# Step 0 start-up reworked: three-part first load, split row loads for steps 1 to 4, column 0 built by mirroring the summed row, and column sums seeded by the scalar engine

A Trainium2 kernel in raw Bass, reviewed for correctness before it was run.

## The reference

~~~python
import numpy as np
import jax
import jax.numpy as jnp
def _softmax(x, axis=-1):
    return jax.nn.softmax(x, axis=axis)
def _gelu(x):
    return jax.nn.gelu(x, approximate=True)
def _silu(x):
    return jax.nn.silu(x)
def _sigmoid(x):
    return jax.nn.sigmoid(x)
def _layernorm(x, axis=-1, eps=1e-05):
    m = jnp.mean(x, axis=axis, keepdims=True)
    v = jnp.var(x, axis=axis, keepdims=True)
    return (x - m) / jnp.sqrt(v + eps)
def _scatter_add(tgt, idx, src, axis=0):
    return tgt.at[idx].add(src)
def _segment_sum(src, seg, n):
    return jax.ops.segment_sum(src, seg, n)
kernel_name = 'mk_adj_resnorm_d1_adj_r2_fb550d'
def setup_inputs(seed: int=0):
    np.random.seed(seed)
    _w = jnp.asarray
    def _rec_inputs():
        import jax
        import jax.numpy as jnp
        _gk = jax.random.key(seed)
        x = 7.22e-05 + 1 * jax.random.normal(jax.random.fold_in(_gk, 1), (2048, 512), jnp.float32)
        _w = (1.0 + jnp.arange(2048, dtype=jnp.float32)) ** (-0.5)
        _w = _w / _w.mean()
        _pij = jnp.clip(0.000976562 * _w[:, None] * _w[None, :], 0.0, 1.0)
        _a = jax.random.uniform(jax.random.fold_in(_gk, 2), (2048, 2048)) < _pij
        _a = jnp.logical_or(_a, jnp.swapaxes(_a, -1, -2))
        _a = jnp.logical_or(_a, jnp.eye(2048, dtype=bool))
        _af = _a.astype(jnp.float32)
        _d = jnp.maximum(_af.sum(-1), 1.0) ** (-0.5)
        _af = _af * _d[..., :, None] * _d[..., None, :]
        adj = _af
        return (x, adj)
    x, adj = _rec_inputs()
    def _L0_gnn_setup():
        import jax, jax.numpy as jnp
        import numpy as np
        N = 4096
        D = 512
        def adjacent_mat(adj):
            adj = adj + jnp.eye(adj.shape[0], dtype=adj.dtype)
            deg = jnp.sum(adj, axis=1)
            dinv = jnp.where(deg > 0, deg ** (-0.5), 0.0).astype(adj.dtype)
            return dinv[:, None] * adj * dinv[None, :]
        key = jax.random.key(seed)
        k1, k2 = jax.random.split(key)
        x = jax.random.normal(k1, (N, D), dtype=jnp.float32)
        Coefficient2 = 1e-08 * jnp.ones((N, N), dtype=jnp.float32)
        A = jax.random.uniform(k2, (N, N), dtype=jnp.float32)
        return {'x': x, 'Coefficient2': Coefficient2, 'A': A}
    _L0_gnn_all = _L0_gnn_setup()
    _L0_gnn_in = {k: v for k, v in _L0_gnn_all.items() if k in ()}
    del _L0_gnn_all
    return {'x': x, 'adj': adj}
def reference(x, adj):
    import jax
    import jax.numpy as jnp
    def _L0_gnn_ref(x, Coefficient2, A):
        import jax, jax.numpy as jnp
        import numpy as np
        N = 4096
        D = 512
        def adjacent_mat(adj):
            adj = adj + jnp.eye(adj.shape[0], dtype=adj.dtype)
            deg = jnp.sum(adj, axis=1)
            dinv = jnp.where(deg > 0, deg ** (-0.5), 0.0).astype(adj.dtype)
            return dinv[:, None] * adj * dinv[None, :]
        A_c = jax.lax.stop_gradient(A)
        adj = adjacent_mat((A_c + A_c.T) * 0.5)
        y = Coefficient2 @ adj
        y = y @ x
        return y
    x = _layernorm(x + _L0_gnn_ref(x, adj, adj), axis=-1)
    return x
_drawn_inputs = setup_inputs
def setup_inputs(seed=0):
    import zlib
    import numpy as np
    out = dict(_drawn_inputs(seed))
    spreads = {}
    factors = {}
    for name, (base, spread) in spreads.items():
        noise = np.random.default_rng([zlib.crc32(name.encode()), seed]).standard_normal(out[name].shape)
        drawn = base * np.exp(spread * noise) if base else spread * noise
        out[name] = jnp.asarray(drawn.astype(out[name].dtype))
    for name, factor in factors.items():
        out[name] = (out[name] * factor).astype(out[name].dtype)
    return out
~~~

## The kernel before

This version passed the check below.

~~~python
def build(nc, x, adj, out):
    from contextlib import ExitStack
    import concourse.bass as bass
    from concourse import mybir
    F32, F32R = mybir.dt.float32, mybir.dt.float32r
    ALU = mybir.AluOpType
    ACT = mybir.ActivationFunctionType
    AXIS = mybir.AxisListType
    P = 128
    N, D = x.shape
    NB = N // P
    G = 4
    NR = NB - G
    CB = 4
    NC = NB // CB
    S = 32
    NS = P // S
    SLOTS = 6
    KEPT = 4
    HALVED = 5
    F = 4
    PANEL = NB * P * F
    LOT = G * P * F
    EPS = 1e-5
    TINY = 1e-30
    REST = [3, 2, 1] + list(range(NR - 1, G - 1, -1))
    MADE = list(range(NR, NB)) + [0] + REST
    GROUPS = [3, 0, 2, 1]
    a_rows = adj.rearrange("(b p) (n c) -> b p n c", p=P, c=P)
    a_cols = adj.rearrange("(k p) (m c) -> m p k c", p=P, c=P)
    a_strips = adj.rearrange("(m q u) (g s c) -> m s q u g c", u=NS, q=S, s=NS, c=P)
    x_rows = x.rearrange("(b p) d -> b p d", p=P)
    out_rows = out.rearrange("(b p) d -> b p d", p=P)
    ctx = ExitStack()
    with ctx:
        place = [1152]
        def at(name, shape, dt, offset):
            return nc.alloc_sbuf_tensor_at(name, shape, dt, offset=offset)
        def room(size):
            offset = place[0]
            place[0] += -(-size // 32) * 32
            return offset
        def sb(name, shape, dt):
            size = F
            for n in shape[1:]:
                size *= n
            return at(name, shape, dt, room(size))
        def sem(name):
            return ctx.enter_context(nc.semaphore(name))
        u_hi = sb("u_hi", [P, NB, D], F32R)
        u_lo_at = room(NB * D * F)
        u_lo = at("u_lo", [P, NB, D], F32R, u_lo_at)
        u_x = at("u_x", [P, NB, D], F32, u_lo_at)
        store_at = room((NR - 1) * PANEL)
        store = at("store", [P, NB, NR - 1, P], F32, store_at)
        store_lo = at("store_lo", [P, NB, NR - 1, P], F32R, store_at)
        w_hi_at = room(2 * PANEL)
        w_hi = at("w_hi", [P, 2, NB, P], F32R, w_hi_at)
        early_at = place[0]
        col_slots = [sb(f"col_slot{j}", [P, NB - 2 - j, P], F32) for j in range(3)]
        c0_at = room(PANEL)
        c0 = at("c0", [P, NB, P], F32, c0_at)
        c0_lo = at("c0_lo", [P, NB, P], F32R, c0_at)
        col_acc = sb("col_acc", [P, NB - 1, P], F32)
        lots_at = room(KEPT * 2 * LOT)
        lots_s, lots_r = [[at(f"lots_{name}{j}", [P, n, 2, G, P], dt, where) for j, (n, where) in
                           enumerate(((KEPT, lots_at), (SLOTS - KEPT, w_hi_at + PANEL)))]
                          for name, dt in (("s", F32), ("r", F32R))]
        w_next = at("w_next", [P, NB, P], F32R, early_at)
        x_res = at("x_res", [P, 2, D], F32, early_at)
        y_out = at("y_out", [P, 2, D], F32, early_at + 2 * D * F)
        z3_at = early_at + PANEL
        z0_at = z3_at + 2 * CB * D * F
        z_raw_at = z0_at + 2 * CB * D * F
        z_raw = at("z_raw", [P, 2, 2, D], F32R, z_raw_at)
        assert z_raw_at + 2 * 2 * D * F <= place[0]
        def panel(p, of=store):
            return of[:, :, p - 1]
        z_early = {g: at(f"z{g}", [P, 2, CB, D], F32R, where) for g, where in ((3, z3_at), (0, z0_at))}
        z_panels = {2: 2, 1: 10}
        strips = [panel(p).rearrange("p (u g) c -> p u g c", u=NS) for p in (1, 9)]
        turned = [panel(p) for p in (8, 7)]
        w2_lo = [panel(p, store_lo) for p in (6, 5)]
        def z_tile(g, h, t):
            if g in z_early:
                return z_early[g][:, h, t]
            k, p = 4 * t + 2 * h, z_panels[g]
            return store_lo[:, k:k + 2, p - 1:p + 1].rearrange("p k m c -> p k (m c)")
        def z_strip(g, part, t):
            if g in z_early:
                return z_early[g][part:part + S, :, t]
            p = z_panels[g]
            return store_lo[part:part + S, 4 * t:4 * t + 4, p - 1:p + 1].rearrange("p k m c -> p k (m c)")
        ident = sb("ident", [P, P], F32)
        ident2 = sb("ident2", [P, P], F32)
        ones = sb("ones", [P, 1], F32)
        mhalf = sb("mhalf", [P, 1], F32)
        part_sum = sb("part_sum", [P, NB, 5], F32)
        row_sum = sb("row_sum", [P, NB], F32)
        deg = sb("deg", [P, NB], F32)
        deg_pos = sb("deg_pos", [P, NB], F32)
        deg_safe = sb("deg_safe", [P, NB], F32)
        deg_pow = sb("deg_pow", [P, NB], F32)
        dinv = sb("dinv", [P, NB], F32)
        dinv_half = sb("dinv_half", [P, NB], F32)
        stats = sb("stats", [P, 2, 6], F32)
        mean_var = sb("mean_var", [P, 2, 2], F32)
        var_eps = sb("var_eps", [P, 2], F32)
        rstd = sb("rstd", [P, 2], F32)
        ps = ctx.enter_context(nc.psum_tensor("ps", [P, 8, CB * P], F32))
        acc_last = [ps[:, m] for m in range(G)]
        acc_first = ps[:, G]
        idle = ps[:, G + 1, 0:P]
        csum = ps[:, G + 1]
        tp = [ps[:, n].rearrange("p (b c) -> p b c", c=P) for n in (G + 2, G + 3)]
        parked = [ps[:, m].rearrange("p (b c) -> p b c", c=P) for m in range(G)]
        acc_rest = [ps[:, G + 3], csum, ps[:, G + 2], ps[:, 0]]
        acc2 = [ps[:, 1], ps[:, 2]]
        s_const = sem("constants_made")
        s_ident = sem("ident_made")
        s_in = [sem(f"step_loaded{k}") for k in range(NB)]
        s_half = [sem(f"step_half_loaded{k}") for k in range(1, HALVED)]
        s_in0 = [sem(f"step0_half_loaded{h}") for h in range(2)]
        s_x = [sem(f"x_loaded{k}") for k in range(NB)]
        s_tc = sem("cols_transposed")
        s_add = sem("row_chunk_added")
        s_c0 = sem("col0_chunk_added")
        s_d0 = sem("col0_diag_added")
        s_diag = sem("store_diag_added")
        s_diagl = sem("lot_diag_added")
        s_tm = sem("row_mirrored_in_psum")
        s_mir = sem("mirror_stored")
        s_mhi = sem("corner_hi_ready")
        s_mlo = sem("corner_lo_ready")
        s_near = sem("next_col_acc_made")
        s_ca = sem("last_col_acc_made")
        s_cb = sem("col_acc_made")
        s_ones = sem("col_sum_in_psum")
        s_rsum = sem("row_summed")
        s_deg = sem("deg_made")
        s_safe = sem("deg_safe_made")
        s_pos = sem("deg_pos_made")
        s_pow = sem("deg_pow_made")
        s_dinv = sem("dinv_made")
        s_dhalf = sem("dinv_half_made")
        s_uh = sem("u_hi_ready")
        s_ul = sem("u_lo_ready")
        s_whi = sem("lot_hi_ready")
        s_wlo = sem("lot_lo_ready")
        s_p0hi = sem("panel0_hi_ready")
        s_p0lo = sem("panel0_lo_ready")
        s_prod = sem("step_multiplied")
        s_hi = sem("rest_hi_ready")
        s_lo = sem("rest_lo_ready")
        s_mm = sem("rest_panel_done")
        s_zh = sem("z_hi_ready")
        s_zl = sem("z_lo_ready")
        s_zstrip = [sem(f"z_in_strips{j}") for j in range(2)]
        s_row2 = [sem(f"strips_loaded{j}") for j in range(2)]
        s_at = sem("strips_turned")
        s_hi2 = sem("hi2_ready")
        s_lo2 = sem("lo2_ready")
        s_mm2 = sem("panel2_done")
        s_xres = [sem(f"xres_loaded{j}") for j in range(2)]
        s_res = sem("residual_added")
        s_stat = sem("stats_made")
        s_var = sem("var_made")
        s_veps = sem("var_eps_made")
        s_rstd = sem("rstd_made")
        s_y = sem("y_normalised")
        s_out = [sem(f"out_stored{j}") for j in range(2)]
        block = ctx.enter_context(nc.Block())
        def slot_of(k):
            return KEPT + k if k < SLOTS - KEPT else k % KEPT
        def lot(k, lots, part):
            j = slot_of(k)
            return lots[0][:, j, part] if j < KEPT else lots[1][:, j - KEPT, part]
        def lot_sum(k):
            return lot(k, lots_s, 0)
        def lot_lo(k):
            return lot(k, lots_r, 0)
        def lot_hi(k):
            return lot(k, lots_r, 1)
        def row(k, b0, b1):
            if b1 == 1:
                return c0[:, 0:1]
            if b0 >= NR:
                return lot_sum(k)[:, b0 - NR:b1 - NR]
            return store[:, k, b0 - 1:b1 - 1]
        def col(k, b0, b1):
            return c0[:, b0:b1] if k == 0 else col_slots[(k - 1) % 3][:, b0 - k - 1:b1 - k - 1]
        def chunks_of(k):
            if k == 0:
                return [(0, 1), (1, 5), (5, 9), (9, NR), (NR, NB)]
            return [(b, min(b + CB, NR)) for b in range(k, NR, CB)] + [(max(k, NR), NB)]
        def chunk_at(k):
            return sum(len(chunks_of(j)) for j in range(k))
        def mirrors_of(k):
            parts = [(i, max(b0, k + 1), b1) for i, (b0, b1) in enumerate(chunks_of(k)) if b1 > k + 1]
            return parts[-1:] + parts[:-1]
        def mirror_at(k):
            return sum(len(mirrors_of(j)) for j in range(1, min(k, NR)))
        MIRRORS = mirror_at(NR)
        FIRST = chunks_of(0)[1:]
        FIRST = [(0, FIRST[0][1])] + FIRST[1:]
        def first_group(k):
            return next(n for n, (b0, b1) in enumerate(FIRST) if b0 <= k < b1)
        def near_chunk(k):
            return chunk_at(k) + next(i for i, (b0, b1) in enumerate(chunks_of(k)) if b0 <= k + 1 < b1) + 1
        def last_part(k):
            return (max(k + 2, NR), NB) if k + 2 < NB else None
        def main_part(k):
            return (k + 2, NR) if k + 2 < NR else None
        def last_parts(k):
            return sum(last_part(j) is not None for j in range(k))
        def main_parts(k):
            return sum(main_part(j) is not None for j in range(k))
        def done_by(k):
            if k < 2 or k >= NR:
                return (G + 1) * max(k, 0)
            return (G + 1) * k - (1 if k == 2 else 2 if k == 3 else 3 if k < 8 else G + 1)
        def bank_of(k, i):
            return i % 2 if k < 2 else 0
        def hi_of(n):
            return w_next if n == 1 else w_hi[:, (n + 1) % 2 if n == 0 else n % 2]
        def w_hi2(j):
            return w_hi[:, 1 - j]
        def place_of(m):
            return S * (m % CB), m // CB
        def z_before(n):
            return 64 * (n // 2)
        @block.sync
        def _(sp):
            def load_first():
                h = 9
                sp.dma_start(c0[:, 1:h], a_cols[0, :, 1:h]).then_inc(s_in0[0], 16)
                sp.dma_start(c0[:, 0:1], a_rows[0, :, 0:1]).then_inc(s_in0[0], 16)
                sp.dma_start(store[:, 0, 0:h - 1], a_rows[0, :, 1:h]).then_inc(s_in0[0], 16)
                sp.dma_start(c0[:, h:NB], a_cols[0, :, h:NB]).then_inc(s_in0[1], 16)
                sp.dma_start(store[:, 0, h - 1:NR - 1], a_rows[0, :, h:NR]).then_inc(s_in0[1], 16)
                sp.dma_start(lot_sum(0), a_rows[0, :, NR:NB]).then_inc(s_in0[1], 16)
                sp.dma_start(u_x[:, 0], x_rows[0]).then_inc(s_x[0], 16)
            def load_step(k):
                early = s_half[k - 1] if k < HALVED else s_in[k]
                if k < NR:
                    sp.dma_start(store[:, k, k - 1:NR - 1], a_rows[k, :, k:NR]).then_inc(early, 16)
                if k < NB - 1:
                    if k > 3:
                        sp.wait_ge(s_tc, chunk_at(k - 2))
                    b = k + 2 * CB if k < HALVED else NB
                    sp.dma_start(col(k, k + 1, b), a_cols[k, :, k + 1:b]).then_inc(early, 16)
                    if b < NB:
                        sp.dma_start(col(k, b, NB), a_cols[k, :, b:NB]).then_inc(s_in[k], 16)
                if k >= SLOTS:
                    sp.wait_ge(s_prod, k - KEPT + 1)
                b = max(k, NR)
                sp.dma_start(lot_sum(k)[:, b - NR:G], a_rows[k, :, b:NB]).then_inc(s_in[k], 16)
                sp.dma_start(u_x[:, k], x_rows[k]).then_inc(s_x[k], 16)
            def z_to_strips(n):
                part, g = place_of(MADE[n])
                sp.wait_ge(s_zl, n + 1)
                for t in (0, 2, 1, 3):
                    sp.dma_start(z_strip(g, part, t).bitcast(F32),
                                 z_raw[S * t:S * t + S, n % 2].bitcast(F32)).then_inc(s_zstrip[n % 2], 16)
            def load_strips(q, j):
                for s in (0, 2, 1, 3):
                    sp.dma_start(strips[j][S * s:S * s + S], a_strips[q, s]).then_inc(s_row2[j], 16)
            load_first()
            for k in range(1, NB):
                load_step(k)
            for n in range(NB):
                z_to_strips(n)
                if n == 7:
                    sp.wait_ge(s_mm, 3)
                    load_strips(0, 0)
                if n == 10:
                    sp.wait_ge(s_mm, 6)
                    load_strips(1, 1)
                if n == 12:
                    for j in range(2):
                        sp.dma_start(x_res[:, j], x_rows[j]).then_inc(s_xres[j], 16)
            def next_panel(q, j):
                sp.wait_ge(s_at, NC * (q + 1))
                load_strips(q + 2, j)
                sp.wait_ge(s_res, q + 1)
                sp.dma_start(x_res[:, j], x_rows[q + 2]).then_inc(s_xres[j], 16)
                store_out(q, j)
            def store_out(q, j):
                sp.wait_ge(s_y, q + 1)
                sp.dma_start(out_rows[q], y_out[:, j]).then_inc(s_out[j], 16)
            with sp.Fori(0, NB // 2 - 1) as i:
                for j in range(2):
                    next_panel(2 * i + j, j)
            for j in range(2):
                store_out(NB - 2 + j, j)
            for j in range(2):
                sp.wait_ge(s_out[j], 16 * (NB // 2))
        @block.gpsimd
        def _(pool):
            nc.gpsimd.memset(ones[:], 1.0).then_inc(s_const, 1)
            nc.gpsimd.memset(ident[:], 0.0).then_inc(s_const, 1)
            nc.gpsimd.memset(ident2[:], 0.0).then_inc(s_const, 1)
            nc.gpsimd.memset(mhalf[:], -0.5).then_inc(s_const, 1)
            nc.gpsimd.memset(col_acc[:], 0.0).then_inc(s_const, 1)
            pool.wait_ge(s_const, 5)
            for t, v in ((ident, 1.0), (ident2, 2.0)):
                nc.gpsimd.affine_select(out=t[:], in_=t[:], compare_op=ALU.not_equal, fill=v, base=0,
                                        pattern=[[-1, P]], channel_multiplier=1).then_inc(s_ident, 1)
            pool.wait_ge(s_ident, 2)
            def accumulate(k, b0, b1, signal):
                nc.gpsimd.tensor_tensor(col_acc[:, b0 - 1:b1 - 1], col_acc[:, b0 - 1:b1 - 1], row(k, b0, b1),
                                        ALU.add).then_inc(signal, 1)
            def invert_root(k):
                pool.wait_ge(s_safe, k + 1)
                nc.gpsimd.tensor_tensor(deg_pow[:, k:k + 1], deg_safe[:, k:k + 1], mhalf[:],
                                        ALU.pow).then_inc(s_pow, 1)
                pool.wait_ge(s_pow, k + 1)
                pool.wait_ge(s_pos, k + 1)
                nc.gpsimd.tensor_tensor(dinv[:, k:k + 1], deg_pow[:, k:k + 1], deg_pos[:, k:k + 1],
                                        ALU.mult).then_inc(s_dinv, 1)
            for k in range(NB):
                if k == 0:
                    pool.wait_ge(s_add, near_chunk(0))
                    accumulate(0, 1, 2, s_near)
                invert_root(k)
                if main_part(k):
                    pool.wait_ge(s_ul, k + 1)
                    pool.wait_ge(s_wlo, k + 1)
                    accumulate(k, *main_part(k), s_cb)
                if k + 1 < NB - 1:
                    pool.wait_ge(s_add, near_chunk(k + 1))
                    pool.wait_ge(s_ca, last_parts(k + 1))
                    pool.wait_ge(s_cb, main_parts(k + 1))
                    accumulate(k + 1, k + 2, k + 3, s_near)
                if 1 <= k < NR:
                    diag = store[:, k, k - 1]
                    nc.gpsimd.tensor_tensor(diag, diag, ident2[:], ALU.add).then_inc(s_diag, 1)
            def rstd_of(q, j):
                pool.wait_ge(s_veps, q + 1)
                nc.gpsimd.tensor_tensor(rstd[:, j:j + 1], var_eps[:, j:j + 1], mhalf[:], ALU.pow).then_inc(s_rstd, 1)
            with pool.Fori(0, NB // 2) as i:
                for j in range(2):
                    rstd_of(2 * i + j, j)
        @block.tensor
        def _(pe):
            def passes(out_, hi, lo, mov_hi, mov_lo, first, last):
                nc.tensor.matmul(out_, hi, mov_hi, start=first, stop=False)
                nc.tensor.matmul(out_, hi, mov_lo, start=False, stop=False)
                return nc.tensor.matmul(out_, lo, mov_hi, start=False, stop=last)
            def first_step():
                for i, (b0, b1) in enumerate(chunks_of(0)):
                    if i in (0, 3):
                        pe.wait_ge(s_in0[i // 3], 48)
                    if i >= 2:
                        pe.wait_ge(s_add, i - 1)
                    for b in range(b0, b1):
                        if i:
                            nc.tensor.transpose(parked[i - 1][:, b - b0], row(0, b, b + 1)[:, 0], ident[:])
                    for b in range(b0, b1):
                        last = nc.tensor.transpose(tp[i % 2][:, b - b0], c0[:, b], ident[:])
                    last.then_inc(s_tc, 1)
            def transpose_cols(k, i, b0, b1):
                pe.wait_ge(s_add, chunk_at(k) + i - (k == 1 and i > 0))
                if k > NR + 1:
                    pe.wait_ge(s_mlo, k - 1 - NR)
                for b in range(b0, b1):
                    src = row(k, b, b + 1) if b == k else col(k, b, b + 1)
                    last = nc.tensor.transpose(tp[bank_of(k, i)][:, b - b0], src[:, 0], ident[:])
                last.then_inc(s_tc, 1)
            def mirror(k, n, i, b0, b1):
                pe.wait_ge(s_add, chunk_at(k) + i + 1)
                if n:
                    pe.wait_ge(s_mir, n)
                for b in range(b0, b1):
                    last = nc.tensor.transpose(tp[1][:, b - b0], row(k, b, b + 1)[:, 0], ident[:])
                last.then_inc(s_tm, 1)
            def mirror_corner(k):
                pe.wait_ge(s_diagl, k - NR + 1)
                pe.wait_ge(s_add, chunk_at(k + 2))
                for b in range(k + 1, NB):
                    last = nc.tensor.transpose(tp[0][:, b - k - 1], row(k, b, b + 1)[:, 0], ident[:])
                last.then_inc(s_tm, 1)
            def col_sums(k):
                pe.wait_ge(s_near, k)
                pe.wait_ge(s_deg, k)
                nc.tensor.matmul(csum[:, k:k + 1], col_acc[:, k - 1], ones[:], start=True, stop=True).then_inc(s_ones, 1)
            def multiply_unit(k, m):
                if m == 0:
                    pe.wait_ge(s_ul, k + 1)
                    pe.wait_ge(s_wlo, k + 1)
                    if k > NR:
                        pe.wait_ge(s_mlo, k - NR)
                if m < G:
                    if k == 0:
                        pe.wait_ge(s_c0, m + 1)
                    last = passes(acc_last[m], lot_hi(k)[:, m], lot_lo(k)[:, m], u_hi[:, k], u_lo[:, k],
                                  k == 0, k == NB - 1)
                else:
                    pe.wait_ge(s_p0lo, first_group(k) + 1)
                    last = passes(acc_first, w_hi[:, 0, k], c0_lo[:, k], u_hi[:, k], u_lo[:, k],
                                  k == 0, k == NB - 1)
                    last.then_inc(s_prod, 1)
            def multiply_rest(n, tiles):
                p = REST[n]
                for t in tiles:
                    if n == 0 and t == 0:
                        pe.wait_ge(s_mir, MIRRORS)
                    if t % CB == 0:
                        pe.wait_ge(s_lo, NC * n + t // CB + 1)
                    last = passes(acc_rest[n % 4], hi_of(n)[:, t], store_lo[:, t, p - 1], u_hi[:, t], u_lo[:, t],
                                  t == 0, t == NB - 1)
                if t == NB - 1:
                    last.then_inc(s_mm, 1)
            def keep_busy(n):
                for _ in range(n):
                    nc.tensor.transpose(idle, ident[:], ident[:])
            pe.wait_ge(s_ident, 2)
            keep_busy(20)
            first_step()
            keep_busy(36)
            units = [(j, m) for j in range(NB) for m in range(G + 1)]
            for k in range(1, NB):
                cols_left = list(enumerate(chunks_of(k)))
                mirrors_left = [(mirror_at(k - 1) + n, m) for n, m in enumerate(mirrors_of(k - 1))] if 2 <= k <= NR else []
                units_left = units[done_by(k - 1):done_by(k)]
                if k < HALVED:
                    pe.wait_ge(s_half[k - 1], 32)
                else:
                    pe.wait_ge(s_in[k], 16 * ((k < NR) + (k < NB - 1) + 1))
                if k > NR:
                    t = CB * (k - NR - 1)
                    cols_left = []
                    transpose_cols(k, 0, *chunks_of(k)[0])
                    col_sums(k)
                    multiply_rest(0, [t])
                    mirror_corner(k - 1)
                    multiply_rest(0, range(t + 1, t + CB))
                first = k <= NR
                while cols_left or mirrors_left or units_left:
                    if cols_left:
                        i, (b0, b1) = cols_left.pop(0)
                        if k < HALVED and i == 2:
                            pe.wait_ge(s_in[k], 32)
                        transpose_cols(k, i, b0, b1)
                    if mirrors_left:
                        n, (i, b0, b1) = mirrors_left.pop(0)
                        mirror(k - 1, n, i, b0, b1)
                    if units_left and (units_left[0][0] < k - 1 or k == 1 or not cols_left and not mirrors_left):
                        multiply_unit(*units_left.pop(0))
                    if first:
                        col_sums(k)
                        first = False
            multiply_rest(0, range(CB * (NB - NR - 1), NB - 1))
            for unit in units[done_by(NB - 1):]:
                multiply_unit(*unit)
            multiply_rest(0, range(NB - 1, NB))
            for n in range(1, len(REST)):
                if n == 2:
                    pe.wait_ge(s_mlo, G - 1)
                elif n > 2:
                    pe.wait_ge(s_zl, n + 2 if n > 3 else 1)
                multiply_rest(n, range(NB))
            def multiply2(q, j, ready=lambda i: None):
                for i, g in enumerate(GROUPS):
                    ready(i)
                    pe.wait_ge(s_lo2, NC * q + i + 1)
                    for t in range(CB):
                        last = passes(acc2[j], w_hi2(j)[:, CB * g + t], w2_lo[j][:, CB * g + t],
                                      z_tile(g, 0, t), z_tile(g, 1, t),
                                      i == 0 and t == 0, i == NC - 1 and t == CB - 1)
                last.then_inc(s_mm2, 1)
            def z_ready(i):
                for j in range(2):
                    pe.wait_ge(s_zstrip[j], 128 * (i + 1))
            multiply2(0, 0, z_ready)
            multiply2(1, 1)
            with pe.Fori(1, NB // 2) as i:
                for j in range(2):
                    q = 2 * i + j
                    pe.wait_ge(s_res, q - 1)
                    multiply2(q, j)
        @block.scalar
        def _(act):
            def lot_high(k):
                if k < NR:
                    act.wait_ge(s_add, chunk_at(k + 1))
                else:
                    act.wait_ge(s_diagl, k - NR + 1)
                b = max(k, NR) - NR
                nc.scalar.activation(lot_hi(k)[:, b:G], lot_sum(k)[:, b:G], ACT.Copy).then_inc(s_whi, 1)
            def store_mirrors(k, n0, n1):
                for n, (i, b0, b1) in list(enumerate(mirrors_of(k)))[n0:n1]:
                    act.wait_ge(s_tm, mirror_at(k) + n + 1)
                    nc.scalar.activation(store[:, b0:b1, k - 1], tp[1][:, 0:b1 - b0], ACT.Copy).then_inc(s_mir, 1)
            def corner_high(k):
                act.wait_ge(s_tm, MIRRORS + k - NR + 1)
                act.wait_ge(s_prod, NB - KEPT)
                j = slot_of(k + 1)
                nc.scalar.activation(lots_r[0][:, j:j + NB - 1 - k, 1, k - NR], tp[0][:, 0:NB - 1 - k],
                                     ACT.Copy).then_inc(s_mhi, 1)
            def first_high(n):
                act.wait_ge(s_c0, n + 1)
                if n == 0:
                    act.wait_ge(s_d0, 1)
                b0, b1 = FIRST[n]
                nc.scalar.activation(w_hi[:, 0, b0:b1], c0[:, b0:b1], ACT.Copy).then_inc(s_p0hi, 1)
            def u_high(k):
                act.wait_ge(s_x[k], 16)
                act.wait_ge(s_dinv, k + 1)
                nc.scalar.activation(u_hi[:, k], u_x[:, k], ACT.Copy, scale=dinv[:, k:k + 1]).then_inc(s_uh, 1)
            def rest_high(n, cs=range(NC)):
                if n == 0:
                    act.wait_ge(s_prod, SLOTS - KEPT)
                elif n == 1:
                    act.wait_ge(s_tc, chunk_at(NB))
                elif n == 2:
                    act.wait_ge(s_prod, NB)
                else:
                    act.wait_ge(s_mm, n - 1 if n > 3 else 1)
                act.wait_ge(s_mir, mirror_at(REST[0] + 1) if n == 0 else MIRRORS)
                act.wait_ge(s_diag, REST[0] if n == 0 else NR - 1)
                for c in cs:
                    nc.scalar.activation(hi_of(n)[:, CB * c:CB * c + CB], store[:, CB * c:CB * c + CB, REST[n] - 1],
                                         ACT.Copy).then_inc(s_hi, 1)
            def z_high(n, src):
                m = MADE[n]
                if n >= 2:
                    act.wait_ge(s_zstrip[n % 2], z_before(n))
                nc.scalar.activation(z_raw[:, n % 2, 0], src, ACT.Copy, scale=dinv_half[:, m:m + 1]).then_inc(s_zh, 1)
            def z_rest(n):
                act.wait_ge(s_mm, n + 1)
                z_high(G + 1 + n, acc_rest[n % 4])
            for k in range(NB):
                if 1 <= k - 1 < NR:
                    store_mirrors(k - 1, 0, 1)
                if 2 <= k <= NR:
                    u_high(k - 1)
                if 1 <= k - 1 < NR:
                    store_mirrors(k - 1, 1, NC)
                if k > NR:
                    corner_high(k - 1)
                lot_high(k)
                if k == 0 or k >= NR:
                    u_high(k)
                if k < len(FIRST):
                    first_high(k)
                if NR - NC <= k < NR:
                    rest_high(0, range(k - NR + NC, k - NR + NC + 1))
            rest_high(1)
            act.wait_ge(s_prod, NB)
            act.wait_ge(s_dhalf, 1)
            z_high(0, acc_last[0])
            z_high(1, acc_last[1])
            rest_high(2)
            z_high(2, acc_last[2])
            z_high(3, acc_last[3])
            z_high(4, acc_first)
            z_rest(0)
            rest_high(3)
            z_rest(1)
            for n in range(2, len(REST) - 2):
                z_rest(n)
                rest_high(n + 2)
            def high2(q, j):
                act.wait_ge(s_mm2, q - 1)
                high2_chunks(q, j)
            def high2_chunks(q, j):
                for i, g in enumerate(GROUPS):
                    act.wait_ge(s_at, NC * q + i + 1)
                    nc.scalar.activation(w_hi2(j)[:, CB * g:CB * g + CB], turned[j][:, CB * g:CB * g + CB],
                                         ACT.Copy).then_inc(s_hi2, 1)
            z_rest(len(REST) - 2)
            high2_chunks(0, 0)
            z_rest(len(REST) - 1)
            high2_chunks(1, 1)
            with act.Fori(1, NB // 2) as i:
                for j in range(2):
                    high2(2 * i + j, j)
        @block.vector
        def _(dve):
            def add_chunk(k, i, b0, b1):
                dve.wait_ge(s_tc, chunk_at(k) + i + 1)
                w = row(k, b0, b1)
                bank = tp[bank_of(k, i)]
                nc.vector.scalar_tensor_tensor(w, bank[:, 0:b1 - b0], 1.0, w, ALU.mult, ALU.add,
                                               accum_out=part_sum[:, k, i:i + 1]).then_inc(s_add, 1)
            def degrees(k):
                n = len(chunks_of(k))
                dve.wait_ge(s_add, chunk_at(k + 1))
                if n > 1:
                    nc.vector.tensor_reduce(row_sum[:, k:k + 1], part_sum[:, k, 0:n], AXIS.X, ALU.add).then_inc(s_rsum, 1)
                else:
                    nc.vector.tensor_scalar(row_sum[:, k:k + 1], part_sum[:, k, 0:1], 1.0, None, ALU.mult).then_inc(s_rsum, 1)
                dve.wait_ge(s_rsum, k + 1)
                if k == 0:
                    nc.vector.tensor_scalar(deg[:, 0:1], row_sum[:, 0:1], 0.5, None, ALU.mult).then_inc(s_deg, 1)
                else:
                    dve.wait_ge(s_ones, k)
                    nc.vector.tensor_scalar(deg[:, k:k + 1], csum[:, k:k + 1], row_sum[:, k:k + 1], 0.5, ALU.add,
                                            ALU.mult).then_inc(s_deg, 1)
                dve.wait_ge(s_deg, k + 1)
                nc.vector.tensor_scalar(deg_safe[:, k:k + 1], deg[:, k:k + 1], 1.0, TINY, ALU.add,
                                        ALU.max).then_inc(s_safe, 1)
                nc.vector.tensor_scalar(deg_pos[:, k:k + 1], deg[:, k:k + 1], -1.0, None, ALU.is_gt).then_inc(s_pos, 1)
            def sum_lot(k):
                b0, b1 = last_part(k)
                nc.vector.tensor_tensor(col_acc[:, b0 - 1:b1 - 1], col_acc[:, b0 - 1:b1 - 1], row(k, b0, b1),
                                        ALU.add).then_inc(s_ca, 1)
            def add_col0(n):
                b0, b1 = chunks_of(0)[n + 1]
                nc.vector.tensor_tensor(c0[:, b0:b1], parked[n][:, 0:b1 - b0], c0[:, b0:b1], ALU.add).then_inc(s_c0, 1)
            def first_low(n):
                dve.wait_ge(s_p0hi, n + 1)
                b0, b1 = FIRST[n]
                nc.vector.tensor_tensor(c0_lo[:, b0:b1], c0[:, b0:b1], w_hi[:, 0, b0:b1], ALU.subtract).then_inc(s_p0lo, 1)
            def lot_low(k):
                dve.wait_ge(s_whi, k + 1)
                dve.wait_ge(s_ca, last_parts(k + 1))
                if k + 1 >= NR:
                    dve.wait_ge(s_near, min(k + 1, NB - 1))
                if 1 <= k < NR:
                    dve.wait_ge(s_tm, mirror_at(k) + 1)
                elif NR <= k < NB - 1:
                    dve.wait_ge(s_tm, MIRRORS + k - NR + 1)
                b = max(k, NR) - NR
                nc.vector.tensor_tensor(lot_lo(k)[:, b:G], lot_sum(k)[:, b:G], lot_hi(k)[:, b:G],
                                        ALU.subtract).then_inc(s_wlo, 1)
            def corner_low(k):
                dve.wait_ge(s_mhi, k - NR + 1)
                j = slot_of(k + 1)
                slots = slice(j, j + NB - 1 - k)
                nc.vector.tensor_tensor(lots_r[0][:, slots, 0, k - NR], tp[0][:, 0:NB - 1 - k],
                                        lots_r[0][:, slots, 1, k - NR], ALU.subtract).then_inc(s_mlo, 1)
            def u_low(k):
                dve.wait_ge(s_uh, k + 1)
                nc.vector.scalar_tensor_tensor(u_lo[:, k], u_x[:, k], dinv[:, k:k + 1], u_hi[:, k],
                                               ALU.mult, ALU.subtract).then_inc(s_ul, 1)
            def rest_low(n, cs=range(NC)):
                dve.wait_ge(s_cb, main_parts(REST[0] if n == 0 else NB))
                dve.wait_ge(s_near, REST[0] if n == 0 else NB - 1)
                for c in cs:
                    dve.wait_ge(s_hi, NC * n + c + 1)
                    tiles = slice(CB * c, CB * c + CB)
                    nc.vector.tensor_tensor(store_lo[:, tiles, REST[n] - 1], store[:, tiles, REST[n] - 1],
                                            hi_of(n)[:, tiles], ALU.subtract).then_inc(s_lo, 1)
            def z_low(n, src):
                m = MADE[n]
                dve.wait_ge(s_zh, n + 1)
                nc.vector.scalar_tensor_tensor(z_raw[:, n % 2, 1], src, dinv_half[:, m:m + 1], z_raw[:, n % 2, 0],
                                               ALU.mult, ALU.subtract).then_inc(s_zl, 1)
            dve.wait_ge(s_const, 5)
            dve.wait_ge(s_ident, 2)
            for k in range(NB):
                n = len(chunks_of(k))
                for i, (b0, b1) in enumerate(chunks_of(k)):
                    add_chunk(k, i, b0, b1)
                    if k == 1 and i == 0:
                        first_low(0)
                    if 2 <= k < NR and i == 0:
                        lot_low(k - 1)
                    if 2 <= k < NR and i == 1:
                        u_low(k - 1)
                degrees(k)
                if k == 0:
                    nc.vector.tensor_tensor(c0[:, 0], c0[:, 0], ident2[:], ALU.add).then_inc(s_d0, 1)
                if last_part(k):
                    if k >= 1:
                        dve.wait_ge(s_ca, last_parts(k))
                    sum_lot(k)
                if k == 0:
                    lot_low(0)
                    u_low(0)
                    for n in range(len(FIRST)):
                        add_col0(n)
                if k >= NR and last_part(k):
                    dve.wait_ge(s_ca, last_parts(k + 1))
                if NR <= k < NB - 1:
                    dve.wait_ge(s_near, k + 1)
                if k >= NR:
                    diag = lot_sum(k)[:, k - NR]
                    nc.vector.tensor_tensor(diag, diag, ident2[:], ALU.add).then_inc(s_diagl, 1)
                if k > NR:
                    corner_low(k - 1)
                if k >= NR:
                    lot_low(k - 1)
                if k == NR:
                    u_low(k - 1)
                if k >= NR:
                    u_low(k)
                if 2 <= k <= len(FIRST):
                    first_low(k - 1)
                if NR - NC <= k < NR:
                    rest_low(0, range(k - NR + NC, k - NR + NC + 1))
            lot_low(NB - 1)
            nc.vector.tensor_scalar(dinv_half[:], dinv[:], 0.5, None, ALU.mult).then_inc(s_dhalf, 1)
            rest_low(1)
            z_low(0, acc_last[0])
            z_low(1, acc_last[1])
            rest_low(2)
            z_low(2, acc_last[2])
            z_low(3, acc_last[3])
            z_low(4, acc_first)
            def z_rest(n):
                z_low(G + 1 + n, acc_rest[n % 4])
            def turn(q, i, j):
                g = GROUPS[i]
                nc.vector.transpose(turned[j][:, CB * g:CB * g + CB].rearrange("p t (q u) -> p u t q", u=NS),
                                    strips[j][:, :, g].rearrange("p u (t b) -> p u t b", b=S)).then_inc(s_at, 1)
            def low2(q, i, j):
                dve.wait_ge(s_hi2, NC * q + i + 1)
                tiles = slice(CB * GROUPS[i], CB * GROUPS[i] + CB)
                nc.vector.tensor_tensor(w2_lo[j][:, tiles], turned[j][:, tiles], w_hi2(j)[:, tiles],
                                        ALU.subtract).then_inc(s_lo2, 1)
            z_rest(0)
            rest_low(3)
            z_rest(1)
            for n in range(2, len(REST) - 2):
                z_rest(n)
                rest_low(n + 2)
                if n >= len(REST) - 4:
                    q = n - (len(REST) - 4)
                    dve.wait_ge(s_row2[q], 64)
                    dve.wait_ge(s_mm, n + 1)
                    for i in range(NC):
                        turn(q, i, q)
            z_rest(len(REST) - 2)
            for i in range(NC):
                low2(0, i, 0)
            z_rest(len(REST) - 1)
            for i in range(NC):
                low2(1, i, 1)
            def panel2(q, i, j):
                dve.wait_ge(s_row2[j], 64 * i + 64)
                dve.wait_ge(s_lo2, NC * (q - 1))
                turn(q, 0, j)
                dve.wait_ge(s_mm2, q - 1)
                for c in range(1, NC):
                    turn(q, c, j)
                    low2(q, c - 1, j)
                low2(q, NC - 1, j)
            def finish(q, i, j, again):
                dve.wait_ge(s_xres[j], 16 * i + 16)
                if again:
                    dve.wait_ge(s_out[j], 16 * i)
                dve.wait_ge(s_mm2, q + 1)
                nc.vector.tensor_tensor(y_out[:, j], acc2[j], x_res[:, j], ALU.add).then_inc(s_res, 1)
                dve.wait_ge(s_res, q + 1)
                nc.vector.bn_stats(stats[:, j], y_out[:, j]).then_inc(s_stat, 1)
                dve.wait_ge(s_ident, 2)
                dve.wait_ge(s_stat, q + 1)
                nc.vector.bn_aggr(mean_var[:, j], stats[:, j]).then_inc(s_var, 1)
                dve.wait_ge(s_var, q + 1)
                nc.vector.tensor_scalar(var_eps[:, j:j + 1], mean_var[:, j, 1:2], EPS, None,
                                        ALU.add).then_inc(s_veps, 1)
                dve.wait_ge(s_rstd, q + 1)
                nc.vector.tensor_scalar(y_out[:, j], y_out[:, j], mean_var[:, j, 0:1], rstd[:, j:j + 1],
                                        ALU.subtract, ALU.mult).then_inc(s_y, 1)
            finish(0, 0, 0, False)
            panel2(2, 1, 0)
            finish(1, 0, 1, False)
            with dve.Fori(1, NB // 2 - 1) as i:
                for j in range(2):
                    q = 2 * i + j
                    panel2(q + 1, i + j, 1 - j)
                    finish(q, i, j, True)
            panel2(NB - 1, NB // 2 - 1, 1)
            finish(NB - 2, NB // 2 - 1, 0, True)
            finish(NB - 1, NB // 2 - 1, 1, True)
def kernel(x, adj):
    import numpy as np
    import concourse.bacc as bacc
    from concourse import mybir
    from concourse.bass_utils import run_bass_kernel_spmd
    nc = bacc.Bacc("TRN2", target_bir_lowering=False, num_devices=1, dynamic_dma_scratch_size=1024)
    arrays = {"x": np.ascontiguousarray(x), "adj": np.ascontiguousarray(adj)}
    aps = [nc.dram_tensor(n, a.shape, mybir.dt.float32, kind="ExternalInput").ap() for n, a in arrays.items()]
    out = nc.dram_tensor("out", arrays["x"].shape, mybir.dt.float32, kind="ExternalOutput").ap()
    build(nc, *aps, out)
    return run_bass_kernel_spmd(nc, [arrays], core_ids=[0]).results[0]["out"]
~~~

## The change

The change shortens the start of the kernel, where every engine waits for the first row and column of `adj`. Step 0 is loaded in three parts that follow the chunks, and the rows of steps 1 to 4 are split so that the first chunk can start before the tail lands. Column 0 of the symmetrised matrix is now the PE transpose of the already summed row 0, copied out of PSUM by the scalar engine, which replaces four vector additions. The scalar engine also seeds `col_acc` with a copy of row 0, which removes the GpSimd memset and the first two GpSimd additions.

~~~diff
--- before.py
+++ after.py
@@ -119,13 +119,15 @@
         s_const = sem("constants_made")
         s_ident = sem("ident_made")
         s_in = [sem(f"step_loaded{k}") for k in range(NB)]
         s_half = [sem(f"step_half_loaded{k}") for k in range(1, HALVED)]
-        s_in0 = [sem(f"step0_half_loaded{h}") for h in range(2)]
+        s_tail = [sem(f"row_tail_loaded{k}") for k in range(1, HALVED)]
+        s_in0 = [sem(f"step0_part_loaded{h}") for h in range(3)]
+        s_tm0 = sem("row0_mirrored_in_psum")
         s_x = [sem(f"x_loaded{k}") for k in range(NB)]
         s_tc = sem("cols_transposed")
         s_add = sem("row_chunk_added")
-        s_c0 = sem("col0_chunk_added")
+        s_c0 = sem("col0_chunk_stored")
         s_d0 = sem("col0_diag_added")
         s_diag = sem("store_diag_added")
         s_diagl = sem("lot_diag_added")
         s_tm = sem("row_mirrored_in_psum")
@@ -231,25 +233,27 @@
             return 64 * (n // 2)
         @block.sync
         def _(sp):
             def load_first():
-                h = 9
-                sp.dma_start(c0[:, 1:h], a_cols[0, :, 1:h]).then_inc(s_in0[0], 16)
-                sp.dma_start(c0[:, 0:1], a_rows[0, :, 0:1]).then_inc(s_in0[0], 16)
-                sp.dma_start(store[:, 0, 0:h - 1], a_rows[0, :, 1:h]).then_inc(s_in0[0], 16)
-                sp.dma_start(c0[:, h:NB], a_cols[0, :, h:NB]).then_inc(s_in0[1], 16)
-                sp.dma_start(store[:, 0, h - 1:NR - 1], a_rows[0, :, h:NR]).then_inc(s_in0[1], 16)
-                sp.dma_start(lot_sum(0), a_rows[0, :, NR:NB]).then_inc(s_in0[1], 16)
+                for h, (b0, b1) in enumerate(((1, 5), (5, NR), (NR, NB))):
+                    sp.dma_start(c0[:, b0:b1], a_cols[0, :, b0:b1]).then_inc(s_in0[h], 16)
+                    if h == 0:
+                        sp.dma_start(c0[:, 0:1], a_rows[0, :, 0:1]).then_inc(s_in0[h], 16)
+                    sp.dma_start(row(0, b0, b1), a_rows[0, :, b0:b1]).then_inc(s_in0[h], 16)
                 sp.dma_start(u_x[:, 0], x_rows[0]).then_inc(s_x[0], 16)
             def load_step(k):
                 early = s_half[k - 1] if k < HALVED else s_in[k]
-                if k < NR:
+                if k < HALVED:
+                    sp.dma_start(row(k, k, k + CB), a_rows[k, :, k:k + CB]).then_inc(early, 16)
+                elif k < NR:
                     sp.dma_start(store[:, k, k - 1:NR - 1], a_rows[k, :, k:NR]).then_inc(early, 16)
                 if k < NB - 1:
                     if k > 3:
                         sp.wait_ge(s_tc, chunk_at(k - 2))
                     b = k + 2 * CB if k < HALVED else NB
                     sp.dma_start(col(k, k + 1, b), a_cols[k, :, k + 1:b]).then_inc(early, 16)
+                    if k < HALVED:
+                        sp.dma_start(row(k, k + CB, NR), a_rows[k, :, k + CB:NR]).then_inc(s_tail[k - 1], 16)
                     if b < NB:
                         sp.dma_start(col(k, b, NB), a_cols[k, :, b:NB]).then_inc(s_in[k], 16)
                 if k >= SLOTS:
                     sp.wait_ge(s_prod, k - KEPT + 1)
@@ -296,14 +300,13 @@
             for j in range(2):
                 sp.wait_ge(s_out[j], 16 * (NB // 2))
         @block.gpsimd
         def _(pool):
+            nc.gpsimd.memset(ident[:], 0.0).then_inc(s_const, 1)
             nc.gpsimd.memset(ones[:], 1.0).then_inc(s_const, 1)
-            nc.gpsimd.memset(ident[:], 0.0).then_inc(s_const, 1)
             nc.gpsimd.memset(ident2[:], 0.0).then_inc(s_const, 1)
             nc.gpsimd.memset(mhalf[:], -0.5).then_inc(s_const, 1)
-            nc.gpsimd.memset(col_acc[:], 0.0).then_inc(s_const, 1)
-            pool.wait_ge(s_const, 5)
+            pool.wait_ge(s_const, 4)
             for t, v in ((ident, 1.0), (ident2, 2.0)):
                 nc.gpsimd.affine_select(out=t[:], in_=t[:], compare_op=ALU.not_equal, fill=v, base=0,
                                         pattern=[[-1, P]], channel_multiplier=1).then_inc(s_ident, 1)
             pool.wait_ge(s_ident, 2)
@@ -318,20 +321,18 @@
                 pool.wait_ge(s_pos, k + 1)
                 nc.gpsimd.tensor_tensor(dinv[:, k:k + 1], deg_pow[:, k:k + 1], deg_pos[:, k:k + 1],
                                         ALU.mult).then_inc(s_dinv, 1)
             for k in range(NB):
-                if k == 0:
-                    pool.wait_ge(s_add, near_chunk(0))
-                    accumulate(0, 1, 2, s_near)
                 invert_root(k)
-                if main_part(k):
+                if k >= 1 and main_part(k):
                     pool.wait_ge(s_ul, k + 1)
                     pool.wait_ge(s_wlo, k + 1)
                     accumulate(k, *main_part(k), s_cb)
                 if k + 1 < NB - 1:
                     pool.wait_ge(s_add, near_chunk(k + 1))
                     pool.wait_ge(s_ca, last_parts(k + 1))
                     pool.wait_ge(s_cb, main_parts(k + 1))
+                    pool.wait_ge(s_near, k + 1)
                     accumulate(k + 1, k + 2, k + 3, s_near)
                 if 1 <= k < NR:
                     diag = store[:, k, k - 1]
                     nc.gpsimd.tensor_tensor(diag, diag, ident2[:], ALU.add).then_inc(s_diag, 1)
@@ -348,18 +349,24 @@
                 nc.tensor.matmul(out_, hi, mov_lo, start=False, stop=False)
                 return nc.tensor.matmul(out_, lo, mov_hi, start=False, stop=last)
             def first_step():
                 for i, (b0, b1) in enumerate(chunks_of(0)):
-                    if i in (0, 3):
-                        pe.wait_ge(s_in0[i // 3], 48)
+                    if i in (0, 2, 4):
+                        pe.wait_ge(s_in0[i // 2], 48 if i == 0 else 32)
                     if i >= 2:
                         pe.wait_ge(s_add, i - 1)
                     for b in range(b0, b1):
-                        if i:
-                            nc.tensor.transpose(parked[i - 1][:, b - b0], row(0, b, b + 1)[:, 0], ident[:])
-                    for b in range(b0, b1):
                         last = nc.tensor.transpose(tp[i % 2][:, b - b0], c0[:, b], ident[:])
                     last.then_inc(s_tc, 1)
+                    if i >= 2:
+                        mirror_first(i - 1)
+                mirror_first(NC)
+            def mirror_first(i):
+                b0, b1 = chunks_of(0)[i]
+                pe.wait_ge(s_add, i + 1)
+                for b in range(b0, b1):
+                    last = nc.tensor.transpose(parked[i - 1][:, b - b0], row(0, b, b + 1)[:, 0], ident[:])
+                last.then_inc(s_tm0, 1)
             def transpose_cols(k, i, b0, b1):
                 pe.wait_ge(s_add, chunk_at(k) + i - (k == 1 and i > 0))
                 if k > NR + 1:
                     pe.wait_ge(s_mlo, k - 1 - NR)
@@ -414,11 +421,11 @@
             def keep_busy(n):
                 for _ in range(n):
                     nc.tensor.transpose(idle, ident[:], ident[:])
             pe.wait_ge(s_ident, 2)
-            keep_busy(20)
+            keep_busy(16)
             first_step()
-            keep_busy(36)
+            keep_busy(14)
             units = [(j, m) for j in range(NB) for m in range(G + 1)]
             for k in range(1, NB):
                 cols_left = list(enumerate(chunks_of(k)))
                 mirrors_left = [(mirror_at(k - 1) + n, m) for n, m in enumerate(mirrors_of(k - 1))] if 2 <= k <= NR else []
@@ -439,8 +446,9 @@
                 while cols_left or mirrors_left or units_left:
                     if cols_left:
                         i, (b0, b1) = cols_left.pop(0)
                         if k < HALVED and i == 2:
+                            pe.wait_ge(s_tail[k - 1], 16)
                             pe.wait_ge(s_in[k], 32)
                         transpose_cols(k, i, b0, b1)
                     if mirrors_left:
                         n, (i, b0, b1) = mirrors_left.pop(0)
@@ -497,8 +505,14 @@
                 act.wait_ge(s_prod, NB - KEPT)
                 j = slot_of(k + 1)
                 nc.scalar.activation(lots_r[0][:, j:j + NB - 1 - k, 1, k - NR], tp[0][:, 0:NB - 1 - k],
                                      ACT.Copy).then_inc(s_mhi, 1)
+            def store_first(n):
+                act.wait_ge(s_tm0, n + 1)
+                b0, b1 = chunks_of(0)[n + 1]
+                nc.scalar.activation(c0[:, b0:b1], parked[n][:, 0:b1 - b0], ACT.Copy).then_inc(s_c0, 1)
+            def first_sum(b0, b1, signal):
+                nc.scalar.activation(col_acc[:, b0 - 1:b1 - 1], row(0, b0, b1), ACT.Copy).then_inc(signal, 1)
             def first_high(n):
                 act.wait_ge(s_c0, n + 1)
                 if n == 0:
                     act.wait_ge(s_d0, 1)
@@ -538,11 +552,20 @@
                 if 1 <= k - 1 < NR:
                     store_mirrors(k - 1, 1, NC)
                 if k > NR:
                     corner_high(k - 1)
+                if k == 0:
+                    for n in range(NC - 1):
+                        store_first(n)
                 lot_high(k)
+                if k == 0:
+                    first_sum(*last_part(0), s_ca)
                 if k == 0 or k >= NR:
                     u_high(k)
+                if k == 0:
+                    store_first(NC - 1)
+                    first_sum(1, 2, s_near)
+                    first_sum(*main_part(0), s_cb)
                 if k < len(FIRST):
                     first_high(k)
                 if NR - NC <= k < NR:
                     rest_high(0, range(k - NR + NC, k - NR + NC + 1))
@@ -579,8 +602,10 @@
         @block.vector
         def _(dve):
             def add_chunk(k, i, b0, b1):
                 dve.wait_ge(s_tc, chunk_at(k) + i + 1)
+                if 1 <= k < HALVED and i == 1:
+                    dve.wait_ge(s_tail[k - 1], 16)
                 w = row(k, b0, b1)
                 bank = tp[bank_of(k, i)]
                 nc.vector.scalar_tensor_tensor(w, bank[:, 0:b1 - b0], 1.0, w, ALU.mult, ALU.add,
                                                accum_out=part_sum[:, k, i:i + 1]).then_inc(s_add, 1)
@@ -605,11 +630,8 @@
             def sum_lot(k):
                 b0, b1 = last_part(k)
                 nc.vector.tensor_tensor(col_acc[:, b0 - 1:b1 - 1], col_acc[:, b0 - 1:b1 - 1], row(k, b0, b1),
                                         ALU.add).then_inc(s_ca, 1)
-            def add_col0(n):
-                b0, b1 = chunks_of(0)[n + 1]
-                nc.vector.tensor_tensor(c0[:, b0:b1], parked[n][:, 0:b1 - b0], c0[:, b0:b1], ALU.add).then_inc(s_c0, 1)
             def first_low(n):
                 dve.wait_ge(s_p0hi, n + 1)
                 b0, b1 = FIRST[n]
                 nc.vector.tensor_tensor(c0_lo[:, b0:b1], c0[:, b0:b1], w_hi[:, 0, b0:b1], ALU.subtract).then_inc(s_p0lo, 1)
@@ -617,9 +639,11 @@
                 dve.wait_ge(s_whi, k + 1)
                 dve.wait_ge(s_ca, last_parts(k + 1))
                 if k + 1 >= NR:
                     dve.wait_ge(s_near, min(k + 1, NB - 1))
-                if 1 <= k < NR:
+                if k == 0:
+                    dve.wait_ge(s_tm0, NC)
+                elif k < NR:
                     dve.wait_ge(s_tm, mirror_at(k) + 1)
                 elif NR <= k < NB - 1:
                     dve.wait_ge(s_tm, MIRRORS + k - NR + 1)
                 b = max(k, NR) - NR
@@ -647,9 +671,8 @@
                 m = MADE[n]
                 dve.wait_ge(s_zh, n + 1)
                 nc.vector.scalar_tensor_tensor(z_raw[:, n % 2, 1], src, dinv_half[:, m:m + 1], z_raw[:, n % 2, 0],
                                                ALU.mult, ALU.subtract).then_inc(s_zl, 1)
-            dve.wait_ge(s_const, 5)
             dve.wait_ge(s_ident, 2)
             for k in range(NB):
                 n = len(chunks_of(k))
                 for i, (b0, b1) in enumerate(chunks_of(k)):
@@ -662,17 +685,14 @@
                         u_low(k - 1)
                 degrees(k)
                 if k == 0:
                     nc.vector.tensor_tensor(c0[:, 0], c0[:, 0], ident2[:], ALU.add).then_inc(s_d0, 1)
-                if last_part(k):
-                    if k >= 1:
-                        dve.wait_ge(s_ca, last_parts(k))
+                if k >= 1 and last_part(k):
+                    dve.wait_ge(s_ca, last_parts(k))
                     sum_lot(k)
                 if k == 0:
                     lot_low(0)
                     u_low(0)
-                    for n in range(len(FIRST)):
-                        add_col0(n)
                 if k >= NR and last_part(k):
                     dve.wait_ge(s_ca, last_parts(k + 1))
                 if NR <= k < NB - 1:
                     dve.wait_ge(s_near, k + 1)
~~~

## The check

The check is the build for the chip, then a run in the instruction-level simulator with its race detector on. The run must end, and the outputs must be finite and agree with the reference within bounds. The ways it can end:

A. it passes
B. a data race: two accesses to the same memory (SBUF, PSUM or DRAM) that nothing orders, a PSUM bank conflict among them
C. a semaphore race: a wait that different increments can meet, or an increment or clear that is not ordered with a wait and can change what the wait sees
D. deadlock or hang: instructions wait on each other for ever, whether the build finds the cycle, the simulator stops, or the run times out
E. NaN or inf turns up in an output or on the way
F. wrong values: finite, but they differ from the reference by more than the check allows
G. a read of memory that was never written or still holds another tile's data, or an access out of bounds
H. the build refuses the kernel: no space, an operand or instruction that the hardware rules do not allow, or a check of the builder such as low-precision accumulation
I. the chip stops the program with an error

## The review, before the run

Constants: NB=16, NR=12, CB=NC=G=4, HALVED=5. `chunks_of(0)` is (0,1),(1,5),(5,9),(9,12),(12,16).

**Least trusted place: `col_acc` without its memset, and three semaphores that now have two incrementing engines.**
- Coverage: `first_sum` writes blocks (1,2), (2,12) and (12,16). These are `col_acc` columns 0, 1–10 and 11–14, so all 15 are written.
- `s_near`: ACT gives the first increment. Pool's next one follows the new `pool.wait_ge(s_near, k + 1)`, so it cannot come first. PE's `col_sums(1)` waits for 1, which only ACT can supply.
- `s_cb`: Pool waits for `main_parts(1)` = 1 before `accumulate(1, 2, 3, s_near)`, and so before its own first `s_cb` increment.
- `s_ca`: `lot_low(0)` waits for `last_parts(1)` = 1, and `sum_lot(1)` waits for 1 again before DVE increments.
- The increments on each semaphore are therefore totally ordered, and no read of `col_acc` precedes its seed.

**Column 0.**
- `mirror_first(i)` waits `s_add >= i + 1`, so row chunk i already holds A[0,b] + A[b,0]ᵀ. Its transpose is the block the old addition made, with the same fp32 sums.
- ACT overwrites `c0[:, b0:b1]` after `s_tm0`. The PE transposes that read the raw `c0` chunk precede it through `s_tc`, the DVE add, `s_add` and `mirror_first`. The DMA writes are ordered through `s_in0`.
- `first_high(n)` waits `s_c0 >= n + 1`, plus `s_d0` for block 0. `first_low` follows through `s_p0hi`.

**PSUM.**
- `parked[n]` is bank n. PE writes it, ACT reads it, and `multiply_unit(0, m)` restarts the bank only after `s_c0 >= m + 1`.
- The (9,12) chunk writes and reads only three blocks.
- `tp` alternates banks 6 and 7, with waits `s_add >= i - 1`. Chunk 4 frees bank 6 by `s_add >= 5` before step 1.
- `keep_busy` stays in bank 5, before the first `csum`.

**In-place overwrites.**
- `lot_lo(0)` lies over `lot_sum(0)`. Its readers are `lot_high` (`s_whi`), the ACT seed (`s_ca`) and the PE mirror, now covered by `dve.wait_ge(s_tm0, NC)`, which reaches 4.
- The later overwrite of `store[:, 0, ...]` in `rest_low(0)` waits `s_cb >= 3` and `s_near >= 3`. The mirror reads are covered by the earlier `s_tm0` wait on DVE.

**Load counts.**
- `s_in0` receives 48, 32 and 32. The waits are 48 at i=0 and 32 at i=2 and i=4; chunk 3 lies inside the second part.
- For k=1..4, `s_half` receives a 16 for the row head and a 16 for the column, against a wait of 32.
- The tail row gives `s_tail` 16. DVE waits on it at i=1, the first chunk to read the tail, and PE waits on it at i=2.
- `s_in[k]` still gets 32. For k=4 the tail is (8,12) and the column half reaches block 12, which fits the chunks.
- The k=4 tail now sits behind `s_tc >= 9`. That needs only step 1, whose loads are already issued.

**Deadlock.**
- DVE's five adds need only `s_tc`. PE's mirrors need those adds. ACT's `store_first` needs the mirrors.
- `u_high(0)` needs `s_dinv` from `invert_root(0)`, which follows `degrees(0)`. In its loop over k, Pool no longer does anything before that.
- ACT then supplies `s_near` and `s_cb`, and `first_high(0)`. DVE at step 1 waits for `s_p0hi`, which depends on nothing in PE's step 1.
- No cycle remains.

**Small items checked.**
- `s_const` has four memsets and a wait of 4, and the old DVE wait of 5 is gone.
- `ones`, `mhalf` and both identities are ordered by `s_const` and `s_ident`.
- About 97 semaphores are named, against the 256 per NeuronCore in the Trainium skill's overview page, of which some are reserved.
- Shapes match in every `first_sum` and `store_first`, and fp32 `ACT.Copy` from PSUM was already used in `store_mirrors`.
- `row(0, 1, 2)` avoids the `b1 == 1` case.
- SBUF placement is unchanged.

Chances: A 93%, B 2%, C 2%, D 1%, E 0.5%, F 0.5%, G 0.5%, H 0.4%, I 0.1%.

Forecast: A.

## The result

The version passed the check. It also gave the right result on a Trainium2 chip.

## Which parts matter

Each of these was run through the same check:

- the change without its part at lines 245 to 305 (from `if k < NR:`) of the kernel before: deadlocked ("DeadlockException: Deadlock detected! / simulate(): machine quiescent with 13 timeline(s) still parked — deadlock: /   core 0 I-115: parked on SemWait { wait: SyncWait { sync_type: semaphore, id: 146, ant_name: Some("cols_transposed"), wait_mode: sem_ge_imm, wait_value: Some(9), wait_reg: None }, receive_overhead_ns: 0 }")
- the change without its part at lines 322 to 362 (from `if k == 0:`) of the kernel before: failed with a data race ("RaceCondition: Single-core race (core 0) / READ(store_52) without proper synchronization with prior op WRITE(store_52) that updates step0_part_loaded1 to 32, but this READ only waited on step0_part_loaded1 >= 0. The prior op is SDMA packets on HWDGE queue of SP (qSPDynamicHW) engines 0,1,2,3,4,5,6,7,8,9,10,11,12,13,14,15 (#4 on engine 0). / Prior Instruction I-94 :  SP DMACopy out=[dt.float32@store_52_set+512:[[22528, 128], [1, 896]]] in=[dt.float32@adj_set+640:[[2048, 128], [1, 896]]] queue=qSPDynamicHW mode=Copy oob_is_err=True cce_op=AluOpType.bypass ")

## Why

**Part loads of step 0.** `load_first` gives its three semaphores 48, 32 and 32. The waits `pe.wait_ge(s_in0[i // 2], 48 if i == 0 else 32)` at i = 0, 2, 4 each ask for the full total. Chunk (9,12) needs no wait of its own, because the second part spans (5,12).

A run bears out the need for the wait at i = 2. With the part from line 322 left out, the old `first_step` waits for loads only at i = 0 and 3, and the check reports a race. The write named is `store_52_set+512` with 896 elements, which is blocks 5 to 11 of row 0 (512/128 = 4, stored as b − 1). The read had waited on `step0_part_loaded1 >= 0`. The excerpt does not name the reader; in code order the first unguarded one is the old transpose of `row(0, b, b + 1)` at i = 2.

**Split rows of steps 1 to 4.** The row head and the first column part give `s_half` 32. The tail gives `s_tail[k - 1]` 16. `add_chunk` at i = 1 is the first reader of the tail, and it waits 16 there.

With the part from line 245 left out, nothing increments `s_tail`, while its waits stay. On PE at k = 1, two `transpose_cols` come first and bring `s_tc` to 7. Then comes the `s_tail[0]` wait, and after it the chunks that would bring `s_tc` to 9. On DVE the same missing increment holds `add_chunk` for k = 1, i = 1. SP, in `load_step(4)`, waits for `chunk_at(2)` = 5 + 4 = 9. The printed line is a wait on `cols_transposed` for 9. DVE's only wait for 9 stands behind its `s_tail` wait, so the line fits SP. This is a chain that ends at a missing increment, not a cycle.

**Seeding `col_acc` without a memset.** The three copies cover blocks (1,2), (2,12) and (12,16), so all 15 columns are seeded, and the waits below put each seed before the first addition to its columns. Each semaphore with a new second incrementer has an ordering wait:
- `s_ca`: DVE waits `last_parts(1)` = 1 before `sum_lot(1)`.
- `s_cb`: Pool waits `main_parts(1)` = 1 before its first increment.
- `s_near`: `pool.wait_ge(s_near, k + 1)` puts ACT's increment first.

Without that last line the order would rest on ACT issuing its `s_near` copy before its `s_cb` copy. Whether the check accepts that is not run.

**Column 0 from the mirrored sum.** `mirror_first(i)` waits `s_add >= i + 1`, the increment of row chunk i. A wait of i would allow the raw row to be turned (not run). The ACT copy over `c0` follows the earlier reads of raw `c0` through `s_tc`, the DVE addition, `s_add` and `s_tm0`. Bank m is restarted only after `pe.wait_ge(s_c0, m + 1)`.

**`lot_low(0)` over `lot_sum(0)`.** The new PE reader of that lot is covered by `dve.wait_ge(s_tm0, NC)`. ACT's readers are covered by `s_whi` and `s_ca`. Dropping the `s_tm0` wait would leave the mirror of chunk (12,16) unordered with the overwrite (not run).

**Not settled.** Both runs left out large parts and failed over the load semaphores. Neither tests the seed, the `s_near` wait or the `s_tm0` wait by itself. No timing is shown, so the gain is not established.

## On a chip

A simulator pass leaves open how the engines and DMAs interleave at the chip's real speeds; here the version also gave the right result on a Trainium2 chip, as stated with the result, which settles the values for that run. The speed, including the effect of the smaller `keep_busy` counts, rests on nothing shown.

## The review in hindsight

The review was right. Its leading step was to treat the semaphores with two incrementers as the weakest place and close each with a wait and a number: `s_near` by `pool.wait_ge(s_near, k + 1)`, `s_cb` by `main_parts(1)` = 1, `s_ca` by `last_parts(1)` = 1. It also checked that the three seeds cover all 15 columns.

Its load counts, "`s_in0` receives 48, 32 and 32" and "The tail row gives `s_tail` 16", match the two runs with parts left out: one raced on `step0_part_loaded1`, and the other deadlocked without the `s_tail` increments. The one load total that they print is the 32 of `step0_part_loaded1`, and they bear on the load semaphores only. The review's points on the seed, the mirrored column and the `s_tm0` wait agree with the pass, but no run isolates them.

Its statement that the k = 4 tail waits for `s_tc >= 9`, which needs only step 1, names the wait that the printed deadlock line fits. No real flaw was found.

## What to carry to other kernels

When a load is split into more parts, recount each semaphore's total and find the first reader of each part on every engine. The runs here show two ways to miss: an old wait left an early read unordered with its DMA, and a new wait without its increments stopped the machine. Wait for the full total, since the Trainium skill's page "DMA: Bandwidth & Descriptors" says an intermediate semaphore value does not tell which bytes have landed.
